# A change to a kernel

A Trainium2 kernel in raw Bass. Each change is traced through the code before it is run; then its result is given, and at the end why.

## The inputs

From the reference program:

~~~python
kernel_name = 'mk_perceiver_d2_seqx_r8_e2ea0e'
~~~

The reference program's inputs, by name, type and shape:

~~~text
x: float32 [8, 32, 128]
ctx_1024: float32 [8, 512, 128]
mask_BxS2_bk0: bool [8, 512]
L0_xattn_Wq: float32 [128, 128]
L0_xattn_bq: float32 [128]
L0_xattn_Wkv: float32 [256, 128]
L0_xattn_bkv: float32 [256]
L0_xattn_qn_w: float32 [8]
L0_xattn_qn_b: float32 [8]
L0_xattn_kn_w: float32 [8]
L0_xattn_kn_b: float32 [8]
L0_xattn_Wo: float32 [128, 128]
L0_xattn_bo: float32 [128]
L0_attn_qkv_w: float32 [3072, 128]
L0_attn_qn_w: float32 [64]
L0_attn_qn_b: float32 [64]
L0_attn_kn_w: float32 [64]
L0_attn_kn_b: float32 [64]
L0_attn_sinks: float32 [16]
L0_attn_proj_w: float32 [128, 1024]
L0_attn_proj_b: float32 [128]
L0_ffn_Wg: float32 [128, 8]
L0_ffn_W1: float32 [8, 128, 512]
L0_ffn_b1: float32 [8, 512]
L0_ffn_W2: float32 [8, 512, 128]
L0_ffn_b2: float32 [8, 128]
L0_ffn_Ws1: float32 [128, 512]
L0_ffn_bs1: float32 [512]
L0_ffn_Ws2: float32 [512, 128]
L0_ffn_bs2: float32 [128]
L1_xattn_W_ih: float32 [512, 256]
L1_xattn_W_hh: float32 [512, 128]
L1_xattn_b_ih: float32 [512]
L1_xattn_b_hh: float32 [512]
L1_xattn_Wq: float32 [128, 128]
L1_xattn_Wout: float32 [128, 256]
L1_xattn_b_out: float32 [128]
L1_attn_in_proj_w: float32 [4, 128, 512]
L1_attn_conv_w: float32 [4, 256, 4]
L1_attn_conv_b: float32 [4, 256]
L1_attn_x_proj_w: float32 [4, 256, 40]
L1_attn_dt_proj_w: float32 [4, 8, 256]
L1_attn_dt_proj_b: float32 [4, 256]
L1_attn_A_log: float32 [4, 256, 16]
L1_attn_D: float32 [4, 256]
L1_attn_out_proj_w: float32 [4, 256, 128]
L1_attn_ln_w: float32 [4, 128]
L1_attn_ln_b: float32 [4, 128]
L1_ffn_gate_W: float32 [8, 128]
L1_ffn_gate_b: float32 [8]
L1_ffn_wi_W: float32 [512, 128]
L1_ffn_wi_b: float32 [512]
L1_ffn_wo_W: float32 [128, 512]
L1_ffn_wo_b: float32 [128]
L1_ffn_lora_A: float32 [8, 4, 128]
L1_ffn_lora_B: float32 [8, 512, 4]
~~~

## The kernel

This version passes the check below. Parts that the changes do not touch are left out, as marked.

~~~python
import math
from contextlib import ExitStack
import concourse.bass as bass
import numpy as np
from concourse import mybir
ALU = mybir.AluOpType
ACT = mybir.ActivationFunctionType
AX = mybir.AxisListType.X
F32 = mybir.dt.float32
BF16 = mybir.dt.bfloat16
F16 = mybir.dt.float16
U32 = mybir.dt.uint32
U8 = mybir.dt.uint8
REDUCE = bass.bass_isa.ReduceOp
P = 128
B, S, D = 8, 32, 128
SK = 512
TOK = B * S
NJ = TOK // P
BT = B // NJ
# ... lines 21 to 26 left out
E, F = 8, 512
FC = F // P
ML, MI, MN, MR, MK = 4, 256, 16, 8, 4
MC = MI // P
# ... lines 31 to 38 left out
C_ID, C_CB8, C_BLK8, C_CB64, C_BLK64, C_ROT, C_COS, C_SIN, C_CAUSAL, C_HM, C_HM16, C_IOTA, C_NEG = np.cumsum(
    [0, P, P, P, P, P, P, S, S, S, 4, 16, 8]).tolist()
C_END = C_NEG + B * KC
V_NAMES = [("bq", 1), ("bk", 1), ("bv", 1), ("qw", 1), ("qb", 1), ("kw", 1), ("kb", 1), ("aqw", 1), ("aqb", 1),
           ("akw", 1), ("akb", 1), ("sink", AH), ("b1", E * FC), ("bs1", FC), ("bih", 4), ("bhh", 4),
           ("bout", 1), ("convw", ML * MC * MK), ("convb", ML * MC), ("dtb", ML * MC), ("mD", ML * MC),
           ("alog", ML * MC * MN), ("wib", FC)]
# ... lines 46 to 50 left out
def shape_constants():
    p = np.arange(P)
    c = np.zeros((P, C_END), np.float32)
    c[:, C_ID:C_ID + P] = np.eye(P)
# ... lines 55 to 76 left out
def pat(t, dims, off=0):
    return bass.AP(tensor=t.tensor, offset=t.offset + off, ap=[list(t.ap[0])] + [list(d) for d in dims])
class Steps:
    def __init__(self, eng, sem):
        self.eng, self.sem, self.n, self.base = eng, sem, 0, 0
    def __call__(self, ins):
        self.mark(ins)
        self.sync()
    def mark(self, ins):
        ins.then_inc(self.sem, 1)
        self.n += 1
    def sync(self):
        self.eng.wait_ge(self.sem, self.base + self.n)
def build(nc, arr, out, upto=99):
    with ExitStack() as ctx:
        def sb(name, shape, dt=F32):
            return ctx.enter_context(nc.sbuf_tensor(name, shape, dt))
        sem = {}
# ... lines 95 to 97 left out
        cst = sb("cst", [P, C_END])
# ... lines 99 to 101 left out
        ident = cst[:, C_ID:C_ID + P]
# ... lines 103 to 182 left out
        NG = 4
        NT = MN // NG * MC
        m_in = w1[:, 0:ML * 2 * MI]
        m_x = wqkv[:, 1600:1600 + ML * MC * 2 * MN]
# ... lines 187 to 191 left out
        biasT = sb("m_biasT", [2 * ML * MC, P])
# ... lines 193 to 195 left out
        upad = sb("upad", [P, 2, MC, BT, S + MK - 1])
        m_xT = [oT[:, i * P:(i + 1) * P] for i in range(2)]
        aneg = sb("aneg", [P, ML * MC * MN])
        bct = sb("bct", [P, 2, 2 * MN])
        m_ys = xnT
        consts = sb("m_consts", [P, 4])
        two, shifts, one = consts[:, 0:1], (consts[:, 1:2], consts[:, 2:3]), consts[:, 3:4]
# ... lines 203 to 211 left out
        m_eu, m_lu, m_sg, m_sz, m_abs, m_ln, m_inv, m_zp, m_zz, m_a1, m_a2 = [slot(11 + i // 2, i % 2) for i in range(10)] + [slot(11, 0)]
# ... lines 213 to 216 left out
        psum = ctx.enter_context(nc.psum_tensor("bank", [P, 8 * BANK], F32))
        bank = [psum[:, i * BANK:(i + 1) * BANK] for i in range(8)]
# ... lines 219 to 233 left out
        sems("d_late", "d_ssm", "m_turns", "m_comp", "m_wdt", "m_setup",
             "m_xt", "m_xp", "m_uz", "m_up", "m_uc", "m_sig", "m_uu", "m_p", "m_bcs", "m_inv",
             "m_zp", "m_sq", "m_a1", "m_delta", "m_dt", "m_duT", "m_dg", "m_da", "m_dA", "m_dbu", "m_scan",
# ... lines 237 to 240 left out
        SETUP = ML * MC * (MK + 1) + 3 + 6
# ... lines 242 to 245 left out
        def lstm_loop(engine, half, steps=None):
# ... lines 247 to 271 left out
        def over_pair(t):
            return pat(t, [[0, 2], [1, TOK]])
        @block.sync
        def _(sp):
            sp.dma_start(x_in[:, :, :], arr["x"].rearrange("(j p) d -> p j d", p=P)).then_inc(sem["d_x"], 16)
            sp.dma_start(cst[:, :], arr["cst"]).then_inc(sem["d_par"], 16)
# ... lines 278 to 289 left out
            m_proj = arr["mw"][:, ML * 2 * MI:ML * 2 * MI + ML * MC * (6 * MN + MR)].rearrange("p (n k) -> p n k", n=ML * MC)
            sp.dma_start(m_dt.rearrange("p (n k) -> p n k", n=ML * MC), m_proj[:, :, 6 * MN:]).then_inc(sem["d_ssm"], 16)
# ... lines 292 to 294 left out
            sp.dma_start(m_x.rearrange("p (n k) -> p n k", n=ML * MC), m_proj[:, :, 0:2 * MN]).then_inc(sem["d_late"], 16)
            sp.wait_ge(sem["f_y"], E + 1)
            sp.dma_start(m_in, arr["mw"][:, 0:ML * 2 * MI]).then_inc(sem["d_late"], 16)
            sp.wait_ge(sem["l_gxps"], 4)
            sp.dma_start(m_out, arr["mw"][:, ML * 2 * MI + ML * MC * (6 * MN + MR):]).then_inc(sem["d_late"], 16)
# ... lines 300 to 303 left out
        def _(pool):
# ... lines 305 to 320 left out
            pool.tensor_tensor(xbias[:, :, :], x_in[:, :, :], pat(r("bo"), [[0, NJ], [1, D]]), ALU.add) \
# ... lines 322 to 324 left out
            pool.tensor_tensor(wqk, wqk, pat(wmean[:, :], [[1, 2 * AH], [0, AD]]), ALU.subtract) \
# ... lines 326 to 334 left out
            pool.tensor_tensor(xbias[:, :, :], xres[:, :, :], pat(r("projb"), [[0, NJ], [1, D]]), ALU.add) \
# ... lines 336 to 345 left out
            pool.tensor_tensor(facc[:, :, :], xres[:, :, :], pat(T[:, 15, :], [[0, NJ], [1, D]]), ALU.add) \
# ... lines 347 to 349 left out
            pool.tensor_scalar(neg[:, :], cst[:, C_NEG:C_NEG + BH * KC], 1.0, 0.0, ALU.mult, ALU.add) \
                .then_inc(sem["l_zero"], 1)
            for n in range(ML * MC):
                pool.tensor_scalar(diagd[:, n * P:(n + 1) * P], ident, v("mD", n), 0.0, ALU.mult, ALU.add) \
                    .then_inc(sem["m_setup"], 1)
                for k in range(MK):
                    at = (n * MK + k) * P
                    pool.tensor_scalar(diagc[:, at:at + P], ident, v("convw", n * MK + k), 0.0, ALU.mult, ALU.add) \
                        .then_inc(sem["m_setup"], 1)
            pool.memset(upad[:, :, :, :, :], 0.0).then_inc(sem["m_setup"], 1)
            pool.wait_ge(sem["x_res"], 4)
            for t in decay:
                pool.memset(t.rearrange("p (n s) -> p n s", s=S)[:, :, 0], 0.0).then_inc(sem["m_setup"], 1)
            pool.tensor_scalar(aneg[:, :], aneg[:, :], -1.0, 0.0, ALU.mult, ALU.add).then_inc(sem["m_setup"], 1)
            def tile(c, i):
                return decay[c % 2][:, i * 512:(i + 1) * 512].rearrange("p (n b s) -> p n b s", b=BT, s=S)[:, :, :, 1:]
            pool.wait_ge(sem["m_setup"], SETUP)
            for c in range(2 * ML):
                l, s = divmod(c, 2)
                pool.wait_ge(sem["m_bcs"], c + 1)
                for ng in range(MN // NG):
# ... lines 371 to 377 stand in the diff
                                       pat(aneg[:, :], [[1, NG], [0, BT], [0, S - 1]], (l * MC + ch) * MN + ng * NG),
                                       ALU.mult).then_inc(sem["m_da"], 1)
        @block.scalar
        def _(act):
            step = Steps(act, sem["act_step"])
            act.dma_start(vec[:, :], arr["vec"]).then_inc(sem["d_par"], 16)
            act.dma_start(mask8[:, :], bass.AP(tensor=arr["mask"].tensor, offset=0, ap=[[0, P], [1, B * SK]])) \
               .then_inc(sem["d_mask"], 16)
            act.dma_start(rows[:, :], arr["rows"]).then_inc(sem["d_rows"], 16)
            act.dma_start(wqkv[:, :], arr["qkvT"]).then_inc(sem["d_attn"], 16)
            act.dma_start(projT[:, :], arr["projT"]).then_inc(sem["d_attn"], 16)
            def ln_rstd(n):
                act.wait_ge(sem["ln_var"], n + 1)
                step(act.activation(lnv[:, :], mv[:, :, 1], ACT.Ln, bias=eps5[:, :]))
                act.activation(rs[:, :], lnv[:, :], ACT.Exp, scale=-0.5).then_inc(sem["ln_rstd"], 1)
            act.preload_act_table_set("natural_log_exp_and_others")
            act.wait_ge(sem["eps_ready"], 2)
            act.wait_ge(sem["d_par"], 48)
            act.activation(aneg[:, :], v("alog", 0, ML * MC * MN), ACT.Exp).then_inc(sem["m_setup"], 1)
            ln_rstd(0)
            def k_square(s):
# ... lines 399 to 404 left out
                bias = xw[:, 2 * D:2 * D + 1] if s == 0 else xw[:, 2 * D + 1:2 * D + 2]
                act.activation(T[:, CENTRED[s % 3], 0:w], bank[p][:, 0:w], ACT.Identity, bias=bias)
                act.activation(T[:, 2 + p, 0:w], bank[p][:, 0:w], ACT.Square, bias=bias).then_inc(sem["k_sq"], 1)
            def k_rstd(s):
                w, p = (TOK if s == 0 else SK), s % 2
                act.wait_ge(sem["k_var"], s + 1)
                step(act.activation(T[:, 4 + p, 0:w], bank[2 + p][:, 0:w], ACT.Ln, bias=eps6[:, :]))
                if s >= 2:
                    act.wait_ge(sem["k_hat"], s - 1)
                act.activation(T[:, 6 + p, 0:w], T[:, 4 + p, 0:w], ACT.Exp, scale=-0.5).then_inc(sem["k_rstd"], 1)
# ... lines 415 to 419 left out
            def x_exp(i):
# ... lines 421 to 423 left out
                act.activation(T[:, 2 + i % 2, :], T[:, i % 2, :], ACT.Exp, bias=xneg[:, i:i + 1],
                               accum_out=xz[:, i:i + 1]).then_inc(sem["x_exp"], 1)
            def x_copy_pt(i):
# ... lines 427 to 429 left out
                act.activation(T[:, 6 + i % 2, :], bank[2 + i % 2][:, :], ACT.Copy).then_inc(sem["x_pt"], 1)
# ... lines 431 to 441 left out
            def a_rstd(m):
                act.wait_ge(sem["a_var"], m + 1)
                step(act.activation(T[:, 2 + m % 2, :], bank[2 + m % 2][:, :], ACT.Ln, bias=eps5[:, :]))
                if m >= 2:
                    act.wait_ge(sem["a_z0"], m - 1)
                act.activation(T[:, 4 + m % 2, :], T[:, 2 + m % 2, :], ACT.Exp, scale=-0.5).then_inc(sem["a_rstd"], 1)
            def a_vev(n):
                act.wait_ge(sem["a_vproj"], n + 1)
                act.activation(avals[:, n // 2, (n % 2) * 512:(n % 2) * 512 + 512], bank[4 + n][:, :], ACT.Copy) \
# ... lines 451 to 456 left out
            for j in range(NJ):
                act.wait_ge(sem["a_sub"], j + 1)
                act.activation(T[:, 4 + j, :], T[:, 2 + j, :], ACT.Exp)
                act.activation(asink[:, j, :], asink[:, j, :], ACT.Exp).then_inc(sem["a_exp"], 1)
                for n in ((0,), (1, 2, 3))[j]:
                    a_vev(n)
            for j in range(NJ):
                act.wait_ge(sem["a_pv"], j + 1)
                for half in range(2 - j):
                    act.activation(T[:, 8 + 2 * j + half, :], bank[2 + 2 * j + half][:, :], ACT.Copy) \
                       .then_inc(sem["a_oT"], 1)
            def l_high(i):
                act.wait_ge(sem["l_kv"], i + 1)
                at = i // 2 * SK
                act.activation((vs if i % 2 else ks)[0][:, at:at + SK], bank[6 + i % 2][:, :], ACT.Identity,
                               scale=lscale[:, i % 2:i % 2 + 1]).then_inc(sem["l_hi"], 1)
            ln_rstd(2)
            act.wait_ge(sem["m_turns"], 1)
            for k in range(2):
                act.activation(xpd[:, k * 512:(k + 1) * 512], bank[2 + k][0:MR, :], ACT.Copy).then_inc(sem["m_wdt"], 1)
            act.activation(biasT[:, :], bank[4][0:2 * ML * MC, 0:P], ACT.Copy).then_inc(sem["m_wdt"], 1)
            for l in range(ML):
                act.wait_ge(sem["m_comp"], l + 1)
                act.activation(wdt[l], bank[2 + l][:, :], ACT.Copy).then_inc(sem["m_wdt"], 1)
            act.wait_ge(sem["f_sub"], 1)
            act.activation(lg[:, :, :], lg[:, :, :], ACT.Exp).then_inc(sem["f_exp"], 1)
            act.preload_act_table_set("silu_and_others")
            for e in range(E + 1):
                for q in range(2):
# ... lines 486 to 488 left out
                    for fc in (2 * q, 2 * q + 1):
                        half = slice((fc % 2) * TOK, (fc % 2) * TOK + TOK)
                        bias = v("b1", e * FC + fc) if e < E else v("bs1", fc)
                        ins = act.activation(T[:, 2 * (e % 2) + q, half], bank[2 * (e % 2) + q][:, half], ACT.Silu,
                                             bias=bias)
                    ins.then_inc(sem["f_act"], 1)
                if e == 1:
                    act.wait_ge(sem["l_w"], 4)
                    act.wait_ge(sem["l_scale"], 1)
                    act.activation(lsp[:, 0, :], lw[:, 4 * D:13 * D], ACT.Identity, scale=lscale[:, 2:3]) \
# ... lines 499 to 505 left out
            def to_time(first):
                at = first.ap[1][0]
                return pat(first, [[1, B], [at, S]])
            for g in range(4):
                act.wait_ge(sem["l_gxps"], g + 1)
                share = bank[g][:, 0:TOK].rearrange("p (b t) -> p b t", b=B)
                for to in (gx32[:, 0:1, g * B:(g + 1) * B], gx[:, 0:1, 0, g, :]):
                    ins = act.activation(to_time(to), share, ACT.Identity, bias=gbias[:, g:g + 1],
                                         scale=lgx[:, g // 3:g // 3 + 1])
                ins.then_inc(sem["l_gx"], 1)
            act.preload_act_table_set("exp_and_others")
            def half(main=None, out=None, gates=None):
# ... lines 518 to 524 left out
                if gates:
                    g, t = gates
                    act.wait_ge(sem["g_ps"], nth(g, t))
                    act.activation(gact[:, g, :], bank[GATES[g]][:, 0:4 * BH], ACT.Tanh, scale=lgate[:, :]) \
                       .then_inc(sem["g_act"], 1)
                if main:
                    g, t = main
                    act.wait_ge(sem["s_sum"], nth(g, t))
                    act.activation(esp[:, g, 0, :], ssum[:, g, :], ACT.Exp, scale=lexp[:, :]) \
                       .then_inc(sem["e_hi"], 1)
                    act.activation(e32[:, g, :], ssum[:, g, :], ACT.Exp, scale=lexp[:, :]) \
                       .then_inc(sem["e_32"], 1)
                if gates:
                    g, t = gates
                    act.wait_ge(sem["c_new"], nth(g, t))
                    act.activation(tanhc[:, g, :], c2[:, g, :], ACT.Tanh, scale=0.5).then_inc(sem["c_tanh"], 1)
            act.wait_ge(sem["l_zero"], L_ZEROED)
            lstm_loop(act, half)
            act.preload_act_table_set("natural_log_exp_and_others")
            ln_rstd(4)
            act.wait_ge(sem["m_setup"], SETUP)
            def rstd(c):
                s = c % 2
                act.wait_ge(sem["ln_var"], LN_LAST + 2 + c)
                step(act.activation(lnv[:, s:s + 1], mv[:, s, 1:2], ACT.Ln, bias=eps5[:, :]))
                act.activation(rs[:, s:s + 1], lnv[:, s:s + 1], ACT.Exp, scale=-0.5).then_inc(sem["ln_rstd"], 1)
            def decays(c, first, end):
                for i in range(first, end):
                    act.wait_ge(sem["m_da"], c * NT + i + 1)
                    seqs = decay[c % 2][:, i * 512:(i + 1) * 512].rearrange("p (n s) -> p n s", s=S)[:, :, 1:]
                    act.activation(seqs, seqs, ACT.Exp).then_inc(sem["m_dA"], 1)
# ... lines 556 to 581 stand in the diff
                step(act.activation(m_zz, m_zp, ACT.Square, scale=1.0 / LEAD))
                act.activation(bank[5][:, 0:TOK], m_zz, ACT.Square, bias=shifts[0]).then_inc(sem["m_sq"], 1)
                act.activation(bank[6][:, 0:TOK], m_zz, ACT.Square, bias=shifts[1]).then_inc(sem["m_sq"], 1)
# ... lines 585 to 600 stand in the diff
            ln_rstd(LN_LAST + 1 + 2 * ML)
            act.wait_ge(sem["f_sub"], 2)
            act.activation(lg[:, :, :], lg[:, :, :], ACT.Exp).then_inc(sem["f_exp"], 1)
            for fc in range(FC):
                half = slice((fc % 2) * TOK, (fc % 2) * TOK + TOK)
                act.wait_ge(sem["r_h"], fc + 1)
                act.activation(T[:, fc // 2, half], bank[fc][:, 0:TOK], ACT.Relu, bias=v("wib", fc)) \
                   .then_inc(sem["r_act"], 1)
        @block.vector
        def _(dve):
            step = Steps(dve, sem["dve_step"])
            dve.memset(eps5[:, :], 1e-5).then_inc(sem["eps_ready"], 1)
            dve.memset(eps6[:, :], 1e-6).then_inc(sem["eps_ready"], 1)
            def layernorm(n, src, affine=None):
                for j in range(NJ):
                    step.mark(dve.bn_stats(bn[:, j, :], src[:, j, :]))
                step.sync()
                for j in range(NJ):
                    ins = dve.bn_aggr(mv[:, j, :], bn[:, j, :])
                    if j < NJ - 1:
                        step.mark(ins)
                ins.then_inc(sem["ln_var"], 1)
                if affine is not None:
                    dve.wait_ge(sem["ln_var"], n + 1)
                    step.sync()
                    for j in range(NJ):
                        step.mark(dve.scalar_tensor_tensor(out=xn[:, j, :], in0=src[:, j, :], scalar=mv[:, j, 0:1],
# ... lines 628 to 654 left out
            def v_evac(b):
                dve.wait_ge(sem["v_proj"], b + 1)
                dve.tensor_copy(pat(vx[:, b * KC, :], [[1, SK]]), bank[4 + b % 2][:, :]).then_inc(sem["v_evac"], 1)
            def q_blocks(first):
# ... lines 659 to 661 left out
                for h in (first, first + 1):
                    ins = dve.tensor_scalar(qblk[:, h // 4, :, h % 4, :], T[:, 10, 0:TOK].rearrange("p (b s) -> p b s", b=B),
                                            cst[:, C_HM16 + h:C_HM16 + h + 1], None, ALU.mult)
# ... lines 665 to 692 left out
            def x_heads(b):
# ... lines 694 to 696 left out
                step(dve.tensor_tensor(T[:, 8, 0:P].rearrange("p (h q) -> p h q", h=4),
                                       o[:, 0:P].rearrange("p (h q) -> p h q", h=4),
                                       pat(cst[:, C_HM:C_HM + 4], [[1, 4], [0, S]]), ALU.mult))
                dve.tensor_reduce(oT[:, b * S:(b + 1) * S], pat(T[:, 8, :], [[1, S], [S, 4]]), AX, ALU.add) \
                   .then_inc(sem["x_oT"], 1)
            def l_size(to, of):
                step.mark(dve.tensor_reduce(to, of, AX, ALU.max, apply_absolute_value=True))
# ... lines 704 to 727 left out
            cos = pat(cst[:, C_COS:C_COS + S], [[0, 2 * B], [1, S]])
            sin = pat(cst[:, C_SIN:C_SIN + S], [[0, 2 * B], [1, S]])
# ... lines 730 to 738 left out
            def a_rope(m):
# ... lines 740 to 743 left out
                step.mark(dve.tensor_tensor(by_time(T[:, 10 + p, :]), by_time(T[:, 8 + p, :]), cos, ALU.mult))
# ... lines 745 to 759 left out
            def over_keys(t):
                return pat(t, [[1, AH], [0, S]])
            for j in range(NJ):
                dve.wait_ge(sem["a_score"], j + 1)
                for odd in range(2):
                    step.mark(dve.scalar_tensor_tensor(
                        out=pat(T[:, j, :], [[2 * S, AH // 2], [1, S]], odd * S),
                        in0=bank[j + 2 * odd][:, 0:AH // 2 * S].rearrange("p (h k) -> p h k", k=S), scalar=AD ** -0.5,
                        in1=pat(cst[:, C_CAUSAL:C_CAUSAL + S], [[0, AH // 2], [1, S]]), op0=ALU.mult, op1=ALU.add))
# ... lines 769 to 771 left out
                step.mark(dve.tensor_tensor(asink[:, j, :], v("sink", 0, AH), am[:, j, :], ALU.subtract))
# ... lines 773 to 775 left out
            for j in range(NJ):
# ... lines 777 to 782 left out
                for b in range(BT):
# ... lines 784 to 794 left out
            def over_experts(t):
                return pat(t, [[1, NJ], [0, E]])
            def gate_softmax():
# ... lines 798 to 804 left out
                for j in range(NJ):
                    step.mark(dve.max(m8[:, j, :], lg[:, j, :]))
                step.sync()
                for j in range(NJ):
                    step.mark(dve.max_index(i8[:, j, :], m8[:, j, :], lg[:, j, :]))
# ... lines 810 to 818 left out
            def l_scales():
                dve.wait_ge(sem["l_max"], 1)
                step.mark(dve.tensor_scalar(lpow[:, 0:1], lall[:, 1:2], lall[:, 0:1], float(P), ALU.mult, ALU.mult))
                step.mark(dve.tensor_scalar(lpow[:, 1:2], lall[:, 2:3], lall[:, 0:1], float(P), ALU.mult, ALU.mult))
                step(dve.tensor_copy(lpow[:, 2:3], lall[:, 3:4]))
                step(dve.tensor_scalar(lpow[:, :], lpow[:, :], 1e-20, None, ALU.max))
                step(dve.tensor_tensor(lpow[:, :].bitcast(U32), lpow[:, :].bitcast(U32),
                                       pat(expo[:, :].bitcast(U32), [[0, 3]]), ALU.bitwise_and))
                step(dve.tensor_scalar(linv[:, :], lpow[:, :], 2.0 ** -14, None, ALU.mult))
                step(dve.reciprocal(lscale[:, :], linv[:, :]))
                step.mark(dve.tensor_copy(ones[:, :], pat(lscale[:, 1:2], [[0, P]])))
                step.mark(dve.tensor_scalar(lexp[:, :], linv[:, 0:1], 0.5 / UNIT, None, ALU.mult))
                step(dve.memset(m1[:, :], 0.0))
                step.mark(dve.tensor_scalar(m1[LIFTED:LIFTED + 1, :], pat(lscale[LIFTED:LIFTED + 1, 0:1], [[0, 2]]),
                                            2.0 * UNIT * math.log(E_LIFT), None, ALU.mult))
                step.mark(dve.tensor_scalar(lgate[:, :], linv[:, 2:3], 0.5 / UNIT, None, ALU.mult))
                step.mark(dve.tensor_scalar(loh[:, :], linv[:, 2:3], 1.0 / UNIT, None, ALU.mult))
                for k in range(2):
                    step.mark(dve.tensor_scalar(lgx[:, k:k + 1], lscale[:, 2:3], UNIT * (k + 1), None, ALU.mult))
                step.mark(dve.tensor_tensor(gbias[:, :], v("bih", 0, 4), v("bhh", 0, 4), ALU.add))
                step.sync()
                step.mark(dve.tensor_scalar(gbias[:, 0:3], gbias[:, 0:3], lgx[:, 0:1], None, ALU.mult))
# ... lines 841 to 843 left out
            iota = cst[:, C_IOTA:C_IOTA + E]
# ... lines 845 to 850 left out
            step(dve.tensor_tensor(gw[:, :, :], m8[:, :, 0:2], pat(gm[:, :], [[1, NJ], [0, 2]]), ALU.mult))
            for j in range(NJ):
                for k in range(2):
                    step.mark(dve.tensor_scalar(cw[:, k, j, :], iota, i8f[:, j, k:k + 1], gw[:, j, k:k + 1],
# ... lines 855 to 886 left out
            def parts(t, n, k):
                return pat(t, [[1, n], [n, k]])
            for g in range(4):
# ... lines 890 to 892 left out
                step.mark(dve.tensor_tensor(mid, whole, high, ALU.subtract))
                step(dve.tensor_tensor(rest, whole, high, ALU.subtract))
                dve.tensor_tensor(low, rest, mid, ALU.subtract).then_inc(sem["l_gxlow"], 1)
            def half(main=None, out=None, gates=None):
                if out:
# ... lines 898 to 900 left out
                    step.mark(dve.tensor_tensor(opre[:, g, :], opre[:, g, :], rz[:, g, :], ALU.mult))
# ... lines 902 to 915 left out
                if main:
# ... lines 917 to 920 left out
                    dve.tensor_reduce(ssum[:, g, :], pat(bank[1][:, 0:1], [[1, BH * KC], [BANK, 2], [BH * KC, 2]]),
                                      mybir.AxisListType.XY, ALU.add).then_inc(sem["s_sum"], 1)
                if gates:
# ... lines 924 to 926 left out
                    step.mark(dve.scalar_tensor_tensor(out=fc2[:, g, :], in0=f, scalar=1.0, in1=c2[:, g, :],
                                                       op0=ALU.add, op1=ALU.mult))
                    step.mark(dve.scalar_tensor_tensor(out=ig[:, g, :], in0=i, scalar=1.0, in1=gg,
# ... lines 930 to 933 left out
                    step.mark(dve.tensor_scalar(o1[:, g, :], o, 1.0, UNIT, ALU.add, ALU.mult))
# ... lines 935 to 946 left out
                if main:
                    g, t = main
                    dve.wait_ge(sem["oh_ps"], nth(g, t))
                    step.mark(dve.tensor_scalar(oh[:, g, :], bank[5][:, 0:BH], loh[:, :], v("bout"), ALU.mult, ALU.add))
                    dve.wait_ge(sem["z_ps"], nth(g, t))
                    step(dve.tensor_reduce(zs[:, g, :], pat(bank[4][:, 0:1], [[KC, BH], [BH * KC, 2], [1, KC]]),
                                           mybir.AxisListType.XY, ALU.add))
                    step(dve.reciprocal(rz[:, g, :], zs[:, g, :]))
            for t, x in ((two, 2.0), (shifts[0], SHIFTS[0]), (shifts[1], SHIFTS[1]), (one, 1.0)):
# ... lines 956 to 962 left out
            def scan(q, i):
                n = q * NT + i
                dve.wait_ge(sem["m_dbu"], n + 1)
                dve.wait_ge(sem["m_dA"], n + 1)
                at = slice(i * 512, (i + 1) * 512)
                dve.tensor_tensor_scan(out=hid[q % 2][:, at], data0=decay[q % 2][:, at], data1=bank[i % 4][:, :],
                                       initial=0.0, op0=ALU.mult, op1=ALU.add).then_inc(sem["m_scan"], 1)
            def read_out(q, first, end):
                for n in range(first, end):
                    hT = bank[n // 2 % 4][:, n % 2 * TOK:(n % 2 + 1) * TOK]
                    c_n = bct[:, q % 2, MN + n:MN + n + 1]
                    dve.wait_ge(sem["m_ht"], q * MN // 2 + n // 2 + 1)
                    if n < 2:
                        ins = dve.tensor_scalar(cacc[n], hT, c_n, None, ALU.mult)
                    else:
                        dve.wait_ge(sem["m_cc"], q * MN + n - 1)
                        ins = dve.scalar_tensor_tensor(out=cacc[n % 2], in0=hT, scalar=c_n, in1=cacc[n % 2],
                                                       op0=ALU.mult, op1=ALU.add)
                    ins.then_inc(sem["m_cc"], 1)
            def gate(c):
                dve.wait_ge(sem["m_y"], c + 1)
                dve.tensor_tensor(m_ys[:, :], bank[4][:, 0:TOK], m_gate_z[c % 2], ALU.mult).then_inc(sem["m_g"], 1)
            def residual(c):
                l, s = divmod(c, 2)
                res, off = bank[6][:, 0:D], bank[6][:, D:2 * D]
                dve.wait_ge(sem["m_o"], c + 1)
                step(dve.tensor_tensor(res, xn[:, s, :], bank[5][:, 0:D], ALU.add))
                step(dve.bn_stats(bn[:, s, :], res))
                dve.bn_aggr(mv[:, s, :], bn[:, s, :]).then_inc(sem["ln_var"], 1)
                dve.wait_ge(sem["ln_var"], LN_LAST + 2 + c)
                step.mark(dve.scalar_tensor_tensor(out=off, in0=res, scalar=mv[:, s, 0:1], in1=r("lnw", l * D, D),
                                                   op0=ALU.subtract, op1=ALU.mult))
            def normalised(c):
                l, s = divmod(c, 2)
                dve.wait_ge(sem["ln_rstd"], LN_LAST + 2 + c)
                step.sync()
# ... lines 999 to 1008 stand in the diff
                dve.scalar_tensor_tensor(out=m_zp, in0=bank[7][:, TOK:2 * TOK], scalar=LEAD, in1=m_inv,
                                         op0=ALU.mult, op1=ALU.mult).then_inc(sem["m_zp"], 1)
            def first_factor(c):
                dve.wait_ge(sem["m_sq"], 2 * c + 1)
                dve.wait_ge(sem["m_zp"], c + 1)
                dve.scalar_tensor_tensor(out=m_a1, in0=bank[5][:, 0:TOK], scalar=PLUS[0], in1=m_zp,
                                         op0=ALU.add, op1=ALU.mult).then_inc(sem["m_a1"], 1)
            def steps_of_time(c):
                dve.wait_ge(sem["m_sq"], 2 * c + 2)
                dve.wait_ge(sem["m_a1"], c + 1)
                step(dve.scalar_tensor_tensor(out=m_a2, in0=bank[6][:, 0:TOK], scalar=PLUS[1], in1=m_a1,
                                              op0=ALU.add, op1=ALU.mult))
                dve.scalar_tensor_tensor(out=delta, in0=bank[4][:, 0:TOK], scalar=0.0, in1=m_a2,
                                         op0=ALU.max, op1=ALU.add).then_inc(sem["m_delta"], 1)
                dve.wait_ge(sem["m_delta"], 2 * c + 1)
                dve.tensor_tensor(du, delta, m_gate_u[c % 2], ALU.mult).then_inc(sem["m_delta"], 1)
            gated_u(0)
            gated_z(0)
            ratio(0)
            first_factor(0)
            steps_of_time(0)
            for q in range(2 * ML):
                c = q + 1 if q + 1 < 2 * ML else None
                scan(q, 0)
                if q:
                    gate(q - 1)
                scan(q, 1)
                if q:
                    residual(q - 1)
# ... lines 1038 to 1056 stand in the diff
            dve.wait_ge(sem["ln_xn"], LN_LAST + 1 + 2 * ML)
            step(dve.tensor_tensor(xres[:, :, :], xres[:, :, :], xn[:, :, :], ALU.add))
            layernorm(LN_LAST + 1 + 2 * ML, xres)
            step(dve.tensor_tensor(facc[:, :, :], xres[:, :, :], pat(r("wob"), [[0, NJ], [1, D]]), ALU.add))
            dve.wait_ge(sem["r_gate"], 1)
            step(dve.tensor_tensor(lg[:, :, :], bank[6][:, 0:NJ * E].rearrange("p (j e) -> p j e", j=NJ),
                                   pat(r("gateb", 0, E), [[0, NJ], [1, E]]), ALU.add))
            gate_softmax()
            for j in range(NJ):
                step.mark(dve.tensor_scalar(oneh[:, j, :], iota, i8f[:, j, 0:1], None, ALU.is_equal))
            step.sync()
            dve.wait_ge(sem["r_a"], 1)
            dve.tensor_tensor(loraa[:, :, :].rearrange("p j (e k) -> p (j e) k", k=LR),
                              bank[7][:, 0:NJ * E * LR].rearrange("p (n k) -> p n k", k=LR),
                              pat(oneh[:, :, :], [[1, NJ * E], [0, LR]]), ALU.mult).then_inc(sem["r_am"], 1)
            dve.wait_ge(sem["r_amps"], 1)
            dve.tensor_copy(cwT[:, :], bank[5][0:E * LR, 0:TOK]).then_inc(sem["r_amT"], 1)
            dve.wait_ge(sem["r_o"], 1)
            dve.tensor_tensor(xres[:, :, :], facc[:, :, :], bank[4][:, 0:TOK].rearrange("p (j d) -> p j d", j=NJ),
                              ALU.add).then_inc(sem["x_res"], 2)
        @block.tensor
        def _(pe):
# ... lines 1079 to 1085 left out
            cb8 = cst[:, C_CB8:C_CB8 + P]
# ... lines 1087 to 1110 left out
            def k_var(s):
# ... lines 1112 to 1115 left out
                pe.matmul(bank[2 + p][:, 0:w], cst[:, C_BLK8:C_BLK8 + P], T[:, 2 + p, 0:w], start=True, stop=True) \
# ... lines 1117 to 1172 left out
            def a_var(m):
# ... lines 1174 to 1176 left out
                pe.matmul(bank[2 + m % 2][:, :], cst[:, C_BLK64:C_BLK64 + P], T[:, m % 2, :], start=True, stop=True) \
                  .then_inc(sem["a_var"], 1)
            def a_rot(m):
# ... lines 1180 to 1182 left out
                pe.matmul(bank[4 + m % 2][:, :], cst[:, C_ROT:C_ROT + P], T[:, 8 + m % 2, :], start=True, stop=True) \
# ... lines 1184 to 1196 left out
            for j in range(NJ):
                for h in range(AH):
                    rowsh = slice(AD * (h % 2), AD * (h % 2) + AD)
                    for b in range(BT):
                        at = (h // 2) * TOK + (j * BT + b) * S
# ... lines 1202 to 1229 left out
            for l in range(ML):
                for ch in range(MC):
                    ins = pe.matmul(bank[2 + l][:, ch * MI:(ch + 1) * MI], xpd[:, l * MI + ch * P:l * MI + (ch + 1) * P],
# ... lines 1233 to 1302 left out
            def mm(out, lhsT, rhs, start=False, stop=False):
                return pe.matmul(out, lhsT, rhs, start=start, stop=stop, skip_group_check=True)
# ... lines 1305 to 1307 left out
            def x_gates(g, t):
                for k in range(3):
                    mm(bank[GATES[g]][:, 0:4 * BH], identb, gx[:, bass.ds(t, 1), k, :, g * BH:(g + 1) * BH], start=(k == 0))
            def h_gates(g):
                for k, n in MEETS:
                    for m in range(4):
                        mm(bank[GATES[g]][:, m * BH:(m + 1) * BH], weight(k, 4 + m), hsp[:, g, n, :])
            def output_gates(gates):
                g, t = gates
                for (k, n), ready in zip(MEETS, ("at_hi", "at_hi", "at_lo")):
                    if not (isinstance(t, int) and t == 0):
                        pe.wait_ge(sem[ready], nth(g, t - 1))
                    for m in range(4):
                        ins = mm(bank[GATES[g]][:, m * BH:(m + 1) * BH], weight(k, m), asp[:, g, n, :], stop=(n == 1))
                ins.then_inc(sem["g_ps"], 1)
            def half(main=None, out=None, gates=None):
# ... lines 1324 to 1328 left out
                def scores(k):
                    for i in range(BH * KC):
                        at = (g * BH * KC + i) * P
                        ins = mm(pat(bank[1 + k][:, 0:1], [[BH * KC, 2]], i), ks[k][:, at:at + P],
                                 pat(hsp[:, g, 0, 0:1], [[BH, 2]], i // KC), start=(i == 0), stop=(k == 0))
# ... lines 1334 to 1339 left out
                mm(bank[3][0:BH, 0:P], mc[:, g, :], identb, start=True, stop=True).then_inc(sem["m_t"], 1)
# ... lines 1341 to 1343 left out
                mm(bank[2][:, 0:BH * KC], pat(m1[:, g:g + 1], [[0, P]]), neg[:, :], stop=True) \
# ... lines 1345 to 1347 left out
                for k, n in MEETS:
                    ins = mm(bank[5][:, 0:BH], weight(k, 8), hsp[:, g, n, :], start=(k == 1), stop=(n == 1))
                ins.then_inc(sem["oh_ps"], 1)
                def values(k, n):
                    for i in range(BH * KC):
                        at = (g * BH * KC + i) * P
                        ins = mm(pat(bank[6][:, 0:1], [[BH, n]], i // KC), vs[k][:, at:at + P],
                                 pat(esp[:, g, 0, 0:1], [[BH * KC, n]], i), start=(k == 1 and i == 0), stop=(k == 0))
# ... lines 1356 to 1359 left out
                mm(bank[4][:, 0:2 * BH * KC], ones[:, :], esp[:, g, :, :].rearrange("p k i -> p (k i)"),
                   start=True, stop=True).then_inc(sem["z_ps"], 1)
                values(0, 2).then_inc(sem["v_ps"], 1)
            pe.wait_ge(sem["l_gxlow"], 4)
            pe.wait_ge(sem["l_rest"], 2 * B + 1)
            pe.wait_ge(sem["l_zero"], L_ZEROED)
            for g in range(2):
                x_gates(g, 0)
                h_gates(g)
            lstm_loop(pe, half)
            pe.wait_ge(sem["y_st"], 2 * S)
            for j in range(NJ):
                ins = pe.transpose(bank[7][:, j * P:(j + 1) * P],
                                   yT[:, j * BT:(j + 1) * BT, :].rearrange("p b t -> p (b t)"), ident)
            ins.then_inc(sem["y_tr"], 1)
            def mm(out, lhsT, rhs, start=False, stop=False):
                return pe.matmul(out, lhsT, rhs, start=start, stop=stop, skip_group_check=True)
            def turned(c):
                if c < 2:
                    pe.wait_ge(sem["ln_xn"], 5)
# ... lines 1380 to 1400 stand in the diff
                        at = ((l * MC + ch) * MK + k) * P
                        ins = mm(bank[5][:, ch * P:(ch + 1) * P].rearrange("p (b t) -> p b t", b=BT), diagc[:, at:at + P],
                                 upad[:, s, ch, :, k:k + S], stop=(k == MK - 1))
# ... lines 1404 to 1411 stand in the diff
                        ins = mm(bank[4][:, to * P:(to + 1) * P], wdt[l][:, ch * MI + to * P:ch * MI + (to + 1) * P],
                                 m_gate_u[s][:, ch * P:(ch + 1) * P], stop=(ch == MC - 1))
                ins.then_inc(sem["m_p"], 1)
                for ch in range(MC):
                    at = (l * MC + ch) * 2 * MN
                    ins = mm(bank[7][:, 0:2 * MN], m_gate_u[s][:, ch * P:(ch + 1) * P], m_x[:, at:at + 2 * MN],
                             start=(ch == 0), stop=(ch == MC - 1))
                ins.then_inc(sem["m_p"], 1)
            def turn_du(c):
                pe.wait_ge(sem["m_delta"], 2 * c + 2)
                for ch in range(MC):
                    ins = pe.transpose(bank[7][:, ch * P:(ch + 1) * P], du[:, ch * P:(ch + 1) * P], ident)
                ins.then_inc(sem["m_dt"], 1)
            def scan_input(q, first, end):
                s = q % 2
                for i in range(first, end):
                    ng, ch = divmod(i, MC)
                    if i == 0:
                        pe.wait_ge(sem["m_duT"], q + 1)
                        pe.wait_ge(sem["m_dg"], 4 * (q + 1))
                    if i >= 4:
                        pe.wait_ge(sem["m_scan"], q * NT + i - 3)
                    elif q:
                        pe.wait_ge(sem["m_cc"], (q - 1) * MN + 2 * i + 10)
                    pe.matmul(bank[i % 4][:, :], duT[s][:, ch * P:(ch + 1) * P], diagb[s][:, ng * 512:(ng + 1) * 512],
                              start=True, stop=True).then_inc(sem["m_dbu"], 1)
            def turn_state(q, first, end):
                for k in range(first, end):
                    if k < 4:
                        pe.wait_ge(sem["m_scan"], q * NT + 5 + k)
                    if k >= 4:
                        pe.wait_ge(sem["m_cc"], q * MN + 2 * (k - 4) + 2)
                    for n in (2 * k, 2 * k + 1):
                        for ch in range(MC):
                            at = (n // NG * MC + ch) * 512 + n % NG * P
                            ins = pe.transpose(bank[k % 4][:, n % 2 * TOK + ch * P:n % 2 * TOK + (ch + 1) * P],
                                               hid[q % 2][:, at:at + P], ident)
                    ins.then_inc(sem["m_ht"], 1)
            def skip_y(q):
                l, s = divmod(q, 2)
                for ch in range(MC):
                    mm(bank[4][:, ch * P:(ch + 1) * P], diagd[:, (l * MC + ch) * P:(l * MC + ch + 1) * P],
                       m_gate_u[s][:, ch * P:(ch + 1) * P], start=(ch == 0))
            def sum_y(q):
                for k in range(2):
                    pe.wait_ge(sem["m_cc"], (q + 1) * MN - 1 + k)
                    for ch in range(MC):
                        ins = mm(bank[4][:, ch * P:(ch + 1) * P], cacc[k][:, ch * P:(ch + 1) * P], ident, stop=(k == 1))
                ins.then_inc(sem["m_y"], 1)
            def project_out(c):
                l, s = divmod(c, 2)
                pe.wait_ge(sem["m_g"], c + 1)
                for ch in range(MC):
                    at = (l * MC + ch) * D
                    ins = mm(bank[5][:, 0:D], m_ys[:, ch * P:(ch + 1) * P], m_out[:, at:at + D],
                             start=(ch == 0), stop=(ch == MC - 1))
                ins.then_inc(sem["m_o"], 1)
# ... lines 1469 to 1496 stand in the diff
                if c:
                    turn_du(c)
                skip_y(q)
            sum_y(2 * ML - 1)
            project_out(2 * ML - 1)
            ln_transpose(LN_LAST + 1 + 2 * ML)
            pe.wait_ge(sem["ln_xT"], transposed(LN_LAST + 1 + 2 * ML))
            pe.wait_ge(sem["d_late"], 80)
            lora, wi, wo = fw[:, E:E + E * LR], fw[:, E + E * LR:E + E * LR + F], fw[:, E + E * LR + F:]
            for j in range(NJ):
                ins = pe.matmul(bank[6][:, j * E:(j + 1) * E], xnT[:, j * P:(j + 1) * P], fw[:, 0:E], start=True, stop=True)
            ins.then_inc(sem["r_gate"], 1)
            for j in range(NJ):
                ins = pe.matmul(bank[7][:, j * E * LR:(j + 1) * E * LR], xnT[:, j * P:(j + 1) * P], lora,
                                start=True, stop=True)
            ins.then_inc(sem["r_a"], 1)
            for fc in range(FC):
                if fc == FC - 1:
# ... lines 1515 to 1532 left out
def lay_out(i):
# ... lines 1534 to 1542 left out
    parts = {
# ... lines 1544 to 1552 left out
        "convw": a[n + "conv_w"].reshape(ML * MC, P, MK).transpose(1, 0, 2).reshape(P, -1),
        "convb": a[n + "conv_b"].reshape(ML * MC, P).T, "dtb": a[n + "dt_proj_b"].reshape(ML * MC, P).T,
        "mD": a[n + "D"].reshape(ML * MC, P).T,
        "alog": a[n + "A_log"].reshape(ML * MC, P, MN).transpose(1, 0, 2).reshape(P, -1),
# ... lines 1557 to 1563 left out
    xp = a[n + "x_proj_w"].reshape(ML, MC, P, MR + 2 * MN)
    xp = np.concatenate([xp[..., MR:]] * 3 + [xp[..., :MR]], -1).transpose(2, 0, 1, 3).reshape(P, -1)
    outs = {
        "x": a["x"].reshape(TOK, D), "cst": shape_constants(), "vec": vec, "rows": rows, "wx": wx, "ctxT": ctxT,
# ... lines 1568 to 1596 left out
~~~

## The check

Each version is built for the chip and then run in the instruction-level simulator with its race detector on. The run must end, and the outputs must be finite and agree with the reference within bounds. A version can fail by a data race, a semaphore race, a deadlock, NaN or inf, wrong values, a read of memory that it has not written, or a refusal by the build. The simulator fills memory that was never written with NaN and refuses most reads of bytes that still belong to an earlier tile.

## Change 1, to the kernel above

~~~diff
--- before.py
+++ after.py
@@ -371,7 +371,7 @@
                     pool.tensor_tensor(diagb[s][:, ng * 512:(ng + 1) * 512].rearrange("p (n t) -> p n t", t=P),
                                        pat(ident, [[0, NG], [1, P]]), pat(bct[:, s, ng * NG:(ng + 1) * NG], [[1, NG], [0, P]]),
                                        ALU.mult).then_inc(sem["m_dg"], 1)
-                pool.wait_ge(sem["m_delta"], 2 * c + 2)
+                pool.wait_ge(sem["m_delta"], 2 * c + 1)
                 for i in range(NT):
                     ng, ch = divmod(i, MC)
                     pool.tensor_tensor(tile(c, i), pat(delta, [[0, NG], [S, BT], [1, S - 1]], ch * P + 1),
@@ -556,26 +556,26 @@
             def turned_x(c):
                 act.wait_ge(sem["m_xt"], c + 1)
                 act.activation(m_xT[c % 2], bank[5][:, 0:P], ACT.Copy).then_inc(sem["m_xp"], 1)
+            def padded_u(c):
+                act.wait_ge(sem["m_uz"], 2 * c + 1)
+                act.activation(upad[:, c % 2, :, :, MK - 1:], bank[4][:, 0:TOK].rearrange("p (c b t) -> p c b t", c=MC, b=BT),
+                               ACT.Copy).then_inc(sem["m_up"], 1)
             def prepare(c):
                 s = c % 2
-                act.wait_ge(sem["m_uz"], 2 * c + 1)
-                act.activation(upad[:, s, :, :, MK - 1:], bank[4][:, 0:TOK].rearrange("p (c b t) -> p c b t", c=MC, b=BT),
-                               ACT.Copy).then_inc(sem["m_up"], 1)
+                act.wait_ge(sem["m_uc"], c + 1)
+                step(act.activation(m_eu, bank[5][:, 0:TOK], ACT.Exp, scale=-1.0))
+                step(act.activation(m_lu, m_eu, ACT.Ln, bias=one))
+                act.activation(m_sg, m_lu, ACT.Exp, scale=-1.0).then_inc(sem["m_sig"], 1)
                 act.wait_ge(sem["m_uz"], 2 * c + 2)
                 step(act.activation(m_eu, bank[6][:, 0:TOK], ACT.Exp, scale=-1.0))
                 step(act.activation(m_lu, m_eu, ACT.Ln, bias=one))
                 act.activation(m_sz, m_lu, ACT.Exp, scale=-1.0).then_inc(sem["m_sig"], 1)
-                act.wait_ge(sem["m_uc"], c + 1)
-                step(act.activation(m_eu, bank[5][:, 0:TOK], ACT.Exp, scale=-1.0))
-                step(act.activation(m_lu, m_eu, ACT.Ln, bias=one))
-                act.activation(m_sg, m_lu, ACT.Exp, scale=-1.0).then_inc(sem["m_sig"], 1)
                 act.wait_ge(sem["m_p"], 2 * c + 1)
-                step.mark(act.activation(m_abs, bank[4][:, 0:TOK], ACT.Abs))
+                step(act.activation(m_abs, bank[4][:, 0:TOK], ACT.Abs))
                 act.wait_ge(sem["m_p"], 2 * c + 2)
+                step.mark(act.activation(bank[7][:, TOK:2 * TOK], m_abs, ACT.Exp, scale=-1.0))
                 act.activation(bct[:, s, :], bank[7][:, 0:2 * MN], ACT.Copy).then_inc(sem["m_bcs"], 1)
                 step.sync()
-                act.wait_ge(sem["m_bcs"], c + 1)
-                step(act.activation(bank[7][:, TOK:2 * TOK], m_abs, ACT.Exp, scale=-1.0))
                 step(act.activation(m_ln, bank[7][:, TOK:2 * TOK], ACT.Ln, bias=two))
                 act.activation(m_inv, m_ln, ACT.Exp, scale=-1.0).then_inc(sem["m_inv"], 1)
                 act.wait_ge(sem["m_zp"], c + 1)
@@ -585,16 +585,19 @@
                 act.wait_ge(sem["m_dt"], c + 1)
                 act.activation(duT[s], bank[7][:, 0:TOK], ACT.Copy).then_inc(sem["m_duT"], 1)
             turned_x(0)
+            padded_u(0)
             prepare(0)
             for q in range(2 * ML):
                 c = q + 1 if q + 1 < 2 * ML else None
                 decays(q, 0, 5)
                 if q >= 1:
                     rstd(q - 1)
-                decays(q, 5, 7)
                 if c:
                     turned_x(c)
-                decays(q, 7, NT)
+                decays(q, 5, 6)
+                if c:
+                    padded_u(c)
+                decays(q, 6, NT)
                 if c:
                     prepare(c)
             rstd(2 * ML - 1)
@@ -999,10 +1002,10 @@
                 dve.scalar_tensor_tensor(out=xn[:, s, :], in0=bank[6][:, D:2 * D], scalar=rs[:, s:s + 1],
                                          in1=r("lnb", l * D, D), op0=ALU.mult, op1=ALU.add).then_inc(sem["ln_xn"], 1)
             def gated_u(c):
-                dve.wait_ge(sem["m_sig"], 2 * c + 2)
+                dve.wait_ge(sem["m_sig"], 2 * c + 1)
                 dve.tensor_tensor(m_gate_u[c % 2], bank[5][:, 0:TOK], m_sg, ALU.mult).then_inc(sem["m_uu"], 1)
             def gated_z(c):
-                dve.wait_ge(sem["m_sig"], 2 * c + 1)
+                dve.wait_ge(sem["m_sig"], 2 * c + 2)
                 dve.tensor_tensor(m_gate_z[c % 2], bank[6][:, 0:TOK], m_sz, ALU.mult)
             def ratio(c):
                 dve.wait_ge(sem["m_inv"], c + 1)
@@ -1038,19 +1041,23 @@
                 scan(q, 2)
                 if q:
                     normalised(q - 1)
-                for i in range(3, NT):
+                for i in range(3, 7):
                     scan(q, i)
+                read_out(q, 0, 2)
                 if c:
                     gated_u(c)
+                read_out(q, 2, 3)
+                scan(q, 7)
+                if c:
                     gated_z(c)
-                read_out(q, 0, 7)
+                read_out(q, 3, 6)
                 if c:
                     ratio(c)
-                read_out(q, 7, 10)
+                read_out(q, 6, 8)
                 if c:
                     first_factor(c)
                     steps_of_time(c)
-                read_out(q, 10, MN)
+                read_out(q, 8, MN)
             gate(2 * ML - 1)
             residual(2 * ML - 1)
             normalised(2 * ML - 1)
@@ -1380,21 +1387,18 @@
                 else:
                     pe.wait_ge(sem["ln_xn"], LN_LAST + c)
                 pe.transpose(bank[5][:, 0:P], xn[:, c % 2, :], ident).then_inc(sem["m_xt"], 1)
-            def project_in(c):
+            def project_in(c, z):
                 l, s = divmod(c, 2)
                 pe.wait_ge(sem["m_xp"], c + 1)
-                for n in range(2 * MC):
-                    at = (l * 2 * MC + n) * P
-                    ins = mm(bank[4 if n < MC else 6][:, n % MC * P:(n % MC + 1) * P], m_in[:, at:at + P], m_xT[s],
-                             start=(n % MC == 0), stop=True)
-                    if n % MC == MC - 1:
-                        ins.then_inc(sem["m_uz"], 1)
-            def bias(to, n, start):
-                return mm(to, biasT[:, :], pat(cst[0:2 * ML * MC, C_ID + n:C_ID + n + 1], [[0, P]]), start=start)
+                for n in range(MC):
+                    at = (l * 2 * MC + z * MC + n) * P
+                    ins = mm(bank[6 if z else 4][:, n * P:(n + 1) * P], m_in[:, at:at + P], m_xT[s], start=(n == 0), stop=True)
+                ins.then_inc(sem["m_uz"], 1)
+            def biases(to, n):
+                return mm(to[:, 0:TOK], biasT[:, :], pat(cst[0:2 * ML * MC, C_ID + n:C_ID + n + 1], [[1, MC], [0, P]]), start=True)
             def convolve(c):
                 l, s = divmod(c, 2)
-                for ch in range(MC):
-                    bias(bank[5][:, ch * P:(ch + 1) * P], l * MC + ch, ch == 0)
+                biases(bank[5], l * MC)
                 pe.wait_ge(sem["m_up"], c + 1)
                 for ch in range(MC):
                     for k in range(MK):
@@ -1404,8 +1408,6 @@
                 ins.then_inc(sem["m_uc"], 1)
             def project_u(c):
                 l, s = divmod(c, 2)
-                for to in range(MC):
-                    bias(bank[4][:, to * P:(to + 1) * P], ML * MC + l * MC + to, to == 0)
                 pe.wait_ge(sem["m_uu"], c + 1)
                 for ch in range(MC):
                     for to in range(MC):
@@ -1469,28 +1471,33 @@
             pe.wait_ge(sem["d_late"], 80)
             pe.wait_ge(sem["m_setup"], SETUP)
             turned(0)
-            project_in(0)
+            project_in(0, 0)
             convolve(0)
+            biases(bank[4], ML * MC)
+            project_in(0, 1)
             project_u(0)
             turn_du(0)
             for q in range(2 * ML):
                 c = q + 1 if q + 1 < 2 * ML else None
+                scan_input(q, 0, 2)
                 if q:
-                    scan_input(q, 0, 1)
                     sum_y(q - 1)
-                    scan_input(q, 1, 4)
+                scan_input(q, 2, 3)
+                if q:
                     project_out(q - 1)
-                else:
-                    scan_input(q, 0, 4)
-                scan_input(q, 4, 6)
+                scan_input(q, 3, 6)
                 if c:
                     turned(c)
                 scan_input(q, 6, 7)
                 if c:
-                    project_in(c)
+                    project_in(c, 0)
                     convolve(c)
+                turn_state(q, 0, 1)
+                if c:
+                    biases(bank[4], ML * MC + c // 2 * MC)
+                    project_in(c, 1)
+                turn_state(q, 1, 2)
                 scan_input(q, 7, 8)
-                turn_state(q, 0, 2)
                 if c:
                     project_u(c)
                 turn_state(q, 2, 8)
~~~

### Trace

1. The hunks, in order.
 - Pool: the `m_delta` wait before the decay tiles goes from `2 * c + 2` to `2 * c + 1`.
 - ACT: `padded_u(c)` is split out of `prepare`, and the u sigmoid comes before the z sigmoid (bank 5, bank 6, `m_eu`, `m_lu`, `m_sg`, `m_sz`, `m_sig`). The `Abs` becomes a full step. The bank 7 `Exp` moves ahead of the `bct` copy, and the `m_bcs` self-wait goes.
 - ACT loop: `turned_x` comes after 5 decays, `padded_u` after 6.
 - DVE: the `m_sig` values of `gated_u` and `gated_z` are swapped. Scan 7 and the read-outs are interleaved with the next chunk.
 - PE: `project_in(c, z)` handles one half per call. `biases` makes one matmul for two column groups. `project_u` loses its biases, and the loop is reordered.

2. Pool wait. `steps_of_time(c)` increments `m_delta` at `delta` (value 2c+1) and at `du` (2c+2). The tile multiply reads `delta` and `aneg`, not `du`. For c=0 the wait is 1, for c=7 it is 15, and only the `delta` write can bring each. Does Pool overwrite a decay buffer that is still being scanned? `decay[c%2]` was last read by scans of c-2, which precede `delta(c)` on DVE's strict FIFO. `delta(c+1)` follows scan(c,7), which waits `m_dA` 8c+8, behind all eight `m_da` of c. Both directions hold.

3. `m_sig` and `m_uz`. PE gives `m_uz` 2c+1 for u in bank 4 and 2c+2 for z in bank 6. `padded_u` waits 2c+1 and the z exponential 2c+2. ACT's first `m_sig` increment now follows `m_sg`, and `gated_u` waits 2c+1. The second follows `m_sz`, and `gated_z` waits 2c+2. The prologue on DVE calls `gated_u(0)` and then `gated_z(0)`, which matches.

4. Scratch slots. `m_a2` is `slot(11, 0)`, the same as `m_eu`. Can the earlier `m_eu` of c+1 overwrite `m_a2` while `delta(c)` reads it? `prepare(c)` ends with `act.wait_ge(sem["m_dt"], c + 1)`; `turn_du(c)` raises that after `m_delta` 2c+2. So `delta(c)` is done. Within one prepare, the second `m_eu` step completes after `m_sg` has read `m_lu`, because ACT is FIFO, and the z `Ln` then rewrites `m_lu`. `m_sg` and `m_sz` are distinct slots.

5. Bank 7 on ACT. After `m_p` 2c+2, PE has finished writing columns 0:32. `m_abs` is complete through `step`. The `Exp` writes columns 256:512, the copy reads 0:32, and no bytes overlap, so the old `m_bcs` wait guarded nothing between them. `step.sync()` covers the marked `Exp` before `Ln`. Does PE overwrite 0:256 in `turn_du(c)` while the copy reads? It waits `m_delta`, which follows `m_inv`, an ACT instruction behind the copy in FIFO. For `bct[s]`, the readers of c-2 are `read_out(c-2)` (earlier on DVE than `gated_u(c)`) and Pool's `diagb` (before `m_dg`, which PE waited on). Both precede `m_p` of c.

6. `biases`. The output is 256 columns; the moving operand is 16 partitions with `[[1, MC], [0, P]]`, also 256 elements. Group ch picks identity column n+ch, so row n+ch of `biasT`: l*MC+ch for the convolution, and ML*MC+l*MC+to for the time step through `c // 2 * MC`. That equals the old values; c=7 gives 8+6=14 and 15, inside 16 rows. Is differing dimensionality legal? `x_gates` feeds a multi-dimensional `gx[...]` slice into a flat `[:, 0:4 * BH]` output. The operands are SBUF into one PSUM bank, within 512 columns.

7. Accumulation bits. `biases` with `start=True` clears bank 4 and sets the bits of columns 0:256. `project_u` has no start and adds. Between them `project_in(c, 1)` starts only in bank 6, and `turn_state` and `scan_input` write banks 0 to 3. In `project_in`, n=0 clears and n=1 finds clear bits and overwrites.

8. Bank 4 life. `gate(q-1)` reads it before `m_g`, which `project_out(q-1)` waits on, ahead of `project_in(c, 0)`. `padded_u` reads u; `biases(bank[4])` stands after `convolve`, which waited `m_up` c+1. `m_abs` and `delta` read it before `turn_du(c)` ends its wait, and `skip_y(q)` follows. All are ordered.

9. Banks 5 and 6. `turned(c)` waits for `ln_xn`; normalised(q-1) has by then read bank 6, and residual(q-1) bank 5. The convolution bias in bank 5 comes after `m_xp`, so the copy of xT is finished. The bank 5 and bank 6 squares wait `m_zp`, whose `ratio` is behind both `gated_u` and `gated_z` on DVE. The bank 5 and 6 contents of chunk q were consumed before `m_delta` 2q+2.

10. Could the new interleave deadlock? Middle trip q=3, c=4.
 - PE issues inputs 0 and 1 (`m_cc` 42, 44), then sum_y(2) (47, 48), input 2, project_out(2), which needs gate(2) after scan(3,0), whose input is issued. Inputs 3, 4, 5 need `m_scan` 25, 26; scan 1 precedes the residual and has its input.
 - `turned(4)` needs normalised(2) after scan 2; the input exists. Input 6 needs `m_scan` 27. `project_in(4,0)` needs ACT's `turned_x`, after five decays and rstd(2). `convolve` needs `padded_u(4)`, after decay 5, which comes from Pool alone.
 - `turn_state(0)` waits `m_scan` 29, so scan 4. DVE does scans 3 to 6 with inputs 3 to 6 already issued; scan 6 needs decay 6, after `padded_u` on ACT. No cycle.

11. Continuing. `read_out(0,2)` needs `m_ht` 25. `gated_u(4)` needs `m_sig` 9 from prepare, after decay 7. `read_out(2,3)` needs `m_ht` 26 from `turn_state(1)`, which waits scan 5. Scan 7 needs input 7; PE issues it next with `m_scan` 28. `project_u(4)` needs `gated_u`, already before scan 7. `read_out(3,6)` needs `m_ht` 27: PE's k=2 waits `m_scan` 31, scan 6. `read_out(6,8)` needs k=3, `m_scan` 32, scan 7. `ratio` needs `m_inv`, which ACT raises after its `m_p` waits. PE's k=7 waits `m_cc` 56, met by `read_out(6,8)`, then `turn_du` waits `m_delta`, raised before `read_out(8, MN)`. The loop closes.

12. Banks 0 to 3. Is bank 1 free when `turn_state(1)` writes, with input 7 not yet issued? Input 7 goes to bank 3, and k=3 waits scan 7. k=0, 1, 2 wait scans 4, 5, 6, the last users of banks 0, 1, 2. The states read come from scans 0 to 3 for k below 4. Input 7 follows scan 3 in bank 3.

13. First and last trips. At q=0 the `m_cc` waits of `scan_input` are skipped; `turn_du(0)` before the loop and `m_duT` 1 order bank 7. At q=7 c is None: inputs 0 to 7 and all states remain, and DVE still runs scan 7. `cacc` rewrites at read_out(q,0) wait `m_ht`, raised after sum_y(q-1). The definitions of `cacc`, `hid`, `du` and `m_gate_u` are left out; all were already live together before.

14. Forecast. No fault is met. The riskiest access is the early bias write into bank 4; `pe.wait_ge(sem["m_up"], c + 1)` inside `convolve` closes it. The reordered queues have no cycle, and the values are unchanged. The version should pass; the residual risk is in unseen aliases.

Verdict before the run: it passes the check (chance of passing: 90 in 100).

### Result

The version passed the check. It also gave the right result on a Trainium2 chip.

## Why change 1 passed

A near version failed with a data race:

~~~text
PsumBankConflict: PSUM bank conflict (core 0): DVE READ(bank) and the earlier Activation READ(bank) both use PSUM bank 7, partitions 0-31, and nothing orders them: the earlier instruction is Activation instruction #617 and engine DVE is only synchronized with Activation instructions through #616.
Prior Instruction I-978 : ACT Activation out=[dt.float32@bct_set:[[64, 128], [1, 32]]] in=[dt.float32@bank_set+3584:[[4096, 128], [1, 32]], 0, 1, 0] func=ActivationFunctionType.Copy  update:S[m_bcs]++1
[cut]
~~~

From that version to this one:

~~~diff
--- before.py
+++ after.py
@@ -574,8 +574,9 @@
                 step(act.activation(m_abs, bank[4][:, 0:TOK], ACT.Abs))
                 act.wait_ge(sem["m_p"], 2 * c + 2)
-                step(act.activation(bank[7][:, TOK:2 * TOK], m_abs, ACT.Exp, scale=-1.0))
+                step.mark(act.activation(bank[7][:, TOK:2 * TOK], m_abs, ACT.Exp, scale=-1.0))
+                act.activation(bct[:, s, :], bank[7][:, 0:2 * MN], ACT.Copy).then_inc(sem["m_bcs"], 1)
+                step.sync()
                 step(act.activation(m_ln, bank[7][:, TOK:2 * TOK], ACT.Ln, bias=two))
                 act.activation(m_inv, m_ln, ACT.Exp, scale=-1.0).then_inc(sem["m_inv"], 1)
-                act.activation(bct[:, s, :], bank[7][:, 0:2 * MN], ACT.Copy).then_inc(sem["m_bcs"], 1)
                 act.wait_ge(sem["m_zp"], c + 1)
                 step(act.activation(m_zz, m_zp, ACT.Square, scale=1.0 / LEAD))
~~~

The place that the near version broke was bank 7 in `prepare`. The copy `act.activation(bct[:, s, :], bank[7][:, 0:2 * MN], ACT.Copy)` reads columns 0:32, and `ratio` on DVE reads `bank[7][:, TOK:2 * TOK]`. These are disjoint bytes of one bank. `ratio` waits only for `m_inv`, so the copy must stand before the ACT instruction that raises `m_inv`. In this version it does: it comes after the marked `Exp` and before `Ln` and `m_inv`. ScalarE is a strict FIFO, so the increment covers the copy.

The near version put the copy after `m_inv`. Its message names Activation #617, I-978, reading bank 7 into `bct`, while DVE was synchronized only through #616. The #616 instruction is likely the one that raises `m_inv`, and the cut DVE read is likely that of `ratio`. The one hunk moves the copy ahead and changes nothing else that matters.

The rule is in the message and in the Trainium skill's PSUM page: two engines in one bank and quadrant collide even when both read disjoint columns. By that page the near version would risk the error on a chip too; not run. The kernel before the change had the copy ahead of the bank 7 `Exp`, hence also ahead of `m_inv`.

The trace in hindsight. The forecast was right. Steps 10 and 11, the queue walk, settled the deadlock question. Step 5 stated that `m_inv` is "behind the copy in FIFO", the deciding order, but applied it only to PE's `turn_du`. It tested ACT's own accesses by "no bytes overlap" and never set the copy against DVE's `ratio`, where the bank counts, not the bytes.

Step 10 is false in "Inputs 3, 4, 5 need `m_scan` 25, 26": at q=3 input 3 waits `m_cc` 48; inputs 4 and 5 wait `m_scan` 25 and 26. Since `sum_y(2)` already waits 48, the walk still closes.

Step 13 left the definitions of `cacc`, `hid`, `du` and `m_gate_u` open, as they are not printed; the pass shows no alias that the check catches.

To carry over. When instructions on one engine are reordered around a semaphore increment, check every access to a PSUM bank that now falls after the increment against the waiter's accesses to the same bank and quadrant, reads and disjoint columns included.
